# A change to a kernel

A Trainium2 kernel in raw Bass. Each change is traced through the code before it is run; then its result is given, and at the end why.

## The inputs

The reference program's inputs, by name, type and shape:

~~~text
x: float32 [4, 256, 256]
fside_BxS2xS2_0: float32 [4, 256, 256]
ctx_1024: float32 [4, 256, 128]
L0_attn_w_kv_a: float32 [256, 320]
L0_attn_q_a_gamma: float32 [192]
L0_attn_w_qb: float32 [192, 3072]
L0_attn_kv_a_gamma: float32 [64]
L0_attn_w_kvb: float32 [64, 4096]
L0_attn_w_o: float32 [2048, 256]
L0_ffn_router_w: float32 [32, 256]
L0_ffn_e_bias: float32 [32]
L0_ffn_W_gate: float32 [32, 256, 128]
L0_ffn_W_up: float32 [32, 256, 128]
L0_ffn_W_down: float32 [32, 128, 256]
L0_ffn_shared_gate: float32 [256, 256]
L0_ffn_shared_up: float32 [256, 256]
L0_ffn_shared_down: float32 [256, 256]
~~~

## The kernel

This version passes the check below. Parts that the changes do not touch are left out, as marked.

~~~python
from contextlib import ExitStack
import concourse.bass as bass
from concourse import mybir
ALU = mybir.AluOpType
ACT = mybir.ActivationFunctionType
AX = mybir.AxisListType
F32 = mybir.dt.float32
BF16 = mybir.dt.bfloat16
U32 = mybir.dt.uint32
P = 128
B, S, D = 4, 256, 256
NT = B * S // P
NJ = S // P
KD = D // P
NH, DN, DR, DV, QL, KL = 16, 128, 64, 128, 192, 64
DQK = KL + DR
HC = 4
GH = 4
NHU = B * NH
E, TOPK, NG, TKG = 32, 4, 8, 3
EG = E // NG
CAP = 40
SLOTS = E * CAP
NS = SLOTS // P
XG = 4
NG_E = E // XG
XR = 64
NPAIR = E // 2
W_TOK, W_WT, W_EX = D, D + 1, D + 1 + TOPK
XW = D + 1 + 2 * TOPK
NZ = 10
MIXED = (5, 6, 7)
FINISH = ("combine", 0), ("mix", 5), ("combine", 1), ("mix", 6), ("combine", 2), ("combine", 3), ("mix", 7), (
    "combine", 4)
I = 128
WE = 2 * KD * I + D
SM_SCALE = 1.0 / float(DN + DR) ** 0.5
EPS_LN, EPS_RMS, EPS_Q, QMAX = 1e-5, 1e-6, 1e-6, 127.0
ROUND = 12582912.0
NOSLOT = 4096.0
BANK_S, BANK_PT, BANK_O, BANK_Q, BANK_W = 0, 2, 3, 4, 5
NBANK = 8
PT_DVE = 0
C_ID, C_MASK, C_TRI, C_COS, C_SIN, C_I32, C_I8, C_SLOT0 = 0, 128, 256, 384, 512, 640, 672, 680
C_TOKEN = 712
NCONST = C_TOKEN + NT
C_EXPERT, C_MIXED = NCONST, NCONST + NPAIR
NLATE = NPAIR + len(MIXED) * P
SLOTS_A, SLOTS_B, SLOTS_C = 9, 10, 5
NHOME = SLOTS_A + SLOTS_B + SLOTS_C
CROSS_AND_ROUTE = (
# ... lines 52 to 56 left out
EVEN_SLOT = ("scores", 0, "norm", 1, "q", "probsT", 2, "qT", 3)
ODD_SLOT = ("norm", "scores", "rope", 0, "probsT", 1, "pv", 2, 3)
Y_AT, WX_AT, WX_FIRST = 19, 55, 11
PREP_AT = (5, 12)
FRONT_AT, FRONT_GAPS, FRONT_NEXT = (6, 36, 50), (0, 2, 5, 8), 4
FILL = (
# ... lines 63 to 71 left out
SCATTER_AFTER = ("x_qscale", "x_round", "x_qT", "x_mm", "x_smooth2", "x_scale2", "x_back2", "x_qscale2")
# ... lines 73 to 81 left out
    for p, at in zip((6, 7), PREP_AT):
# ... lines 83 to 85 left out
    for b, at in zip((1, 2, 3), FRONT_AT):
# ... lines 87 to 95 left out
    def late(kind, b):
        return ("scatter", b, int(kind[7:])) if kind.startswith("scatter") else (kind, b)
# ... lines 98 to 101 left out
        at = 4 * NH * (b + 1) + Y_AT
# ... lines 103 to 172 left out
ITEMS = {
# ... lines 174 to 186 left out
        self.at = {}
# ... lines 188 to 190 left out
        for step in steps:
# ... lines 192 to 205 left out
def decoder_layer(nc, x, fside, ctx_w, w_kv_a, q_gamma, w_qb, kv_gamma, w_kvb, w_o, router_w, e_bias,
# ... lines 207 to 209 left out
    xp_dram = nc.dram_tensor("expert_rows", (SLOTS, XW), F32, kind="Internal").ap()
    y_dram = nc.dram_tensor("expert_out", (E * XR, D), F32, kind="Internal").ap()
    with ExitStack() as stack:
        def sb(name, shape, dt=F32):
            return stack.enter_context(nc.sbuf_tensor(name, shape, dt))
        def sem(name):
            return stack.enter_context(nc.semaphore(name))
        psum = stack.enter_context(nc.psum_tensor("psum", [P, NBANK, 512], F32))
# ... lines 218 to 223 left out
        ones_bf = sb("ones_bf16", [P, P], BF16)
        xres = sb("x_residual", [P, NT, D])
        neg_half = sb("neg_half", [P, 1])
        pos_half = sb("pos_half", [P, 1])
        gam_q = sb("gamma_q", [P, QL])
        gam_kv = sb("gamma_kv", [P, KL])
        bias_e = sb("e_bias", [P, E])
        w_mo = sb("w_folded_out", [P, NH // 2, D])
        fs = sb("fside", [P, B, 2, D])
        cx = sb("ctx", [P, B, 2, I])
        rwT = sb("router_wT", [P, KD, E])
        shT = sb("shared_wT", [P, 3, KD, D])
        reg_a = sb("region_a", [P, 6912])
        reg_b = sb("region_b", [P, 8192])
        reg_c = sb("region_c", [P, 4096])
        reg_g = sb("region_g", [P, 4096])
        reg_h = sb("region_h", [P, 4096])
        wq0 = reg_a[:, 0:NH * DN].rearrange("p (h m) -> p h m", h=NH)
        wkq = reg_a[:, 2048:6144].rearrange("p (h m) -> p h m", h=NH)
        wo = reg_b[:, 0:4096].rearrange("p (h d) -> p h d", h=NH)
        qT = reg_b[:, 4096:6144].rearrange("p (c h t) -> p c h t", c=2, h=HC)
        wf0 = reg_c[:, 0:2048].rearrange("p (h m) -> p h m", h=NH)
        wf1 = reg_c[0:64, 2048:4096].rearrange("p (h m) -> p h m", h=NH)
        oT = reg_g[:, :].rearrange("p (b i t) -> p b i t", b=2, i=NH // 2)
        xpT = reg_g[:, 0:KD * (SLOTS + XR - CAP)].rearrange("p (k s) -> p k s", k=KD)
        kv = reg_h[:, 0:1024].rearrange("p (t m) -> p t m", t=NT)
        kT = reg_h[:, 1024:2048].rearrange("p (b m) -> p b m", b=B)
        qn0 = reg_h[:, 2048:3072].rearrange("p (t m) -> p t m", t=NT)
        qn1 = reg_h[0:64, 3072:4096].rearrange("p (t m) -> p t m", t=NT)
        rows = reg_h[:, 0:NS * D].rearrange("p (i d) -> p i d", i=NS)
        def ybuf(g):
            o = (NS * D + g * 2 * D) % (NG_E * 2 * D)
            return reg_h[:, o:o + 2 * D]
        def home(e):
            s = e % NHOME
            if s < SLOTS_A:
                r, o = reg_a, s * WE
            elif s < SLOTS_A + SLOTS_B:
                r, o = reg_b, (s - SLOTS_A) * WE
            else:
                r, o = reg_c, (s - SLOTS_A - SLOTS_B) * WE
            return r[:, o:o + WE]
        def gate_up_of(e):
            return home(e)[:, 0:2 * KD * I].rearrange("p (k m) -> p k m", k=KD)
        def down_of(e):
            return home(e)[:, 2 * KD * I:WE]
# ... lines 270 to 283 left out
        sq = reg_r[:, 1408:1664]
        qn = reg_r[:, 1664:1664 + 2 * QL].rearrange("p (i m) -> p i m", i=2)
        qa = reg_r[:, 0:1024].rearrange("p (i d) -> p i d", i=4)
        gu = reg_r[:, 1024:2048].rearrange("p (i d) -> p i d", i=4)
# ... lines 288 to 311 left out
        rden = sb("rden", [P, B, 3])
        sm = sb("smooth", [P, B, 36])
        qb = sb("q_bf16", [P, 4, D], BF16)
        qTs = sb("qT_bf16", [P, 4, D], BF16)
# ... lines 316 to 325 left out
        ohp = reg_rt[:, 2 * NJ * E:2 * NJ * E + 256]
        chosen = sb("chosen", [P, NT, E], BF16)
        slotf = sb("slot_f32", [P, 4, NJ * TOPK])
        scat = sb("slot_scatter", [P, NT, TOPK], U32)
        gath = sb("slot_gather", [P, NT, TOPK], U32)
        wtok = sb("token_weights", [P, NT, TOPK])
        h3T_flat = h3T[:].rearrange("p b k t -> p (b k t)")
        shw = h3T_flat[:, 0:1536].rearrange("p (i o d) -> p i o d", i=3, o=2)
        gbuf = reg_b[:, 0:2048].rearrange("p (n d) -> p n d", n=8)
        ld = {k: sem("ld_" + k) for k in ("consts", "x0", "x1", "x2", "x3", "wkva", "gam", "fs", "cx", "rw", "sh", "bias", "late", "meta")}
        ld_fold = [sem(f"ld_fold{i}") for i in range(2)]
        ld_rope_cols = [sem(f"ld_rope_cols{i}") for i in range(2)]
        ld_experts = [sem(f"ld_experts{g}") for g in range(E // XG)]
        ld_rows = [sem(f"ld_rows{i}") for i in range(NS // 2)]
        bank_filled = [sem(f"bank_filled{k}") for k in range(NBANK)]
        bank_emptied = [sem(f"bank_emptied{k}") for k in range(NBANK)]
        names = """consts_ready halves_ready zeros_ready padding_ready meta_zeroed onehot_ready
            ln_stats ln_rstd h_ready squares_ready rms_ready lat_ready
            scores_ready max_ready exp_done probs_normed probsT_done probsT_copied heads_done heads_copied
            rope_parts rope_added ratio_ready smooth_root smooth_ready scaledT_w inv_ready q_ready gate_tanh
            ratio2_ready smooth_root2 smooth_ready2 scaledT_a scaledT_c inv2_ready q2_ready
            chosen_ready weights_ready slots_ready gather_ready shared_tanh xp_zeroed expert_tanh combined out_stored
            dve_chain pool_chain""".split()
        sg = {n: sem(n) for n in names}
        scattered = [sem(f"scattered{b}") for b in range(B)]
        y_stored = [sem(f"y_stored{g}") for g in range(NG_E)]
        gathered = [sem(f"gathered{i}") for i in range(8)]
        block = stack.enter_context(nc.Block())
        def c_(o, n):
            return cst[:, o:o + n]
        ident = c_(C_ID, P)
        def bank(item):
            return psum[:, ring.at[item][0], :]
        def wait_empty(eng, item):
            k, before, _, _ = ring.at[item]
            if before:
                eng.wait_ge(bank_emptied[k], before)
        def wait_filled(eng, item):
            k, _, filled, _ = ring.at[item]
            eng.wait_ge(bank_filled[k], filled)
        def wait_emptied(eng, item):
            k, _, _, after = ring.at[item]
            eng.wait_ge(bank_emptied[k], after)
        def fills(ins, item):
            ins.then_inc(bank_filled[ring.at[item][0]], 1)
        def empties(ins, item):
            ins.then_inc(bank_emptied[ring.at[item][0]], 1)
        step_no = {}
        for step in steps:
            kind = "ln" if step[0] in ("ln1_stats", "x_stats", "r_stats") else step[0]
            step_no[step] = sum(1 for k in step_no.values() if k[0] == kind), kind
            step_no[step] = (kind, step_no[step][0])
        def nth(*step):
            return step_no[step][1]
        q_order = [step for step in steps if step[0] == "qT"]
        @block.sync
        def _(sp):
            def load_expert(e):
                s = ld_experts[e // XG]
                w = gate_up_of(e)
                sp.dma_start(w[:, :, 0:I], w_gate[e].rearrange("(k p) i -> p k i", p=P)).then_inc(s, 16)
                sp.dma_start(w[:, :, I:], w_up[e].rearrange("(k p) i -> p k i", p=P)).then_inc(s, 16)
                sp.dma_start(down_of(e), w_down[e]).then_inc(s, 16)
# ... lines 389 to 392 left out
            sp.dma_start(gam_q[:], q_gamma.partition_broadcast(P)).then_inc(ld["gam"], 16)
            sp.dma_start(gam_kv[:], kv_gamma.partition_broadcast(P)).then_inc(ld["gam"], 16)
            wqh = w_qb.rearrange("p (h m) -> p h m", h=NH)
            kvh = w_kvb.rearrange("p (h m) -> p h m", h=NH)
            woh = w_o.rearrange("(h p) d -> p h d", p=P)
            for i in range(2):
                hs = slice(i * NH // 2, (i + 1) * NH // 2)
                sp.dma_start(wkq[0:KL, hs], kvh[:, hs]).then_inc(ld_fold[i], 16)
                sp.dma_start(wq0[:, hs], wqh[0:P, hs, 0:DN]).then_inc(ld_fold[i], 16)
                sp.dma_start(wkq[KL:P, hs, 0:DN], wqh[P:QL, hs, 0:DN]).then_inc(ld_fold[i], 16)
                sp.dma_start(wo[:, hs], woh[:, hs]).then_inc(ld_fold[i], 16)
                sp.dma_start(wf0[:, hs, KL:], wqh[0:P, hs, DN:]).then_inc(ld_rope_cols[i], 16)
                sp.dma_start(wf1[:, hs, KL:], wqh[P:QL, hs, DN:]).then_inc(ld_rope_cols[i], 16)
            sp.dma_start(xres[:, 2:4, :], xt[1]).then_inc(ld["x1"], 16)
            sp.dma_start(xres[:, 4:6, :], xt[2]).then_inc(ld["x2"], 16)
            sp.dma_start(xres[:, 6:8, :], xt[3]).then_inc(ld["x3"], 16)
            sp.dma_start(fs[:], fside.rearrange("b (o p) d -> p b o d", p=P)).then_inc(ld["fs"], 16)
            sp.dma_start(cx[:], ctx_w.rearrange("b (o p) i -> p b o i", p=P)).then_inc(ld["cx"], 16)
            sp.dma_start(rw[0:E, :], router_w).then_inc(ld["rw"], 16)
            sp.dma_start(bias_e[:], e_bias.partition_broadcast(P)).then_inc(ld["bias"], 16)
            for i, w in enumerate((sh_gate, sh_up, sh_down)):
                sp.dma_start(shw[:, i], w.rearrange("(o p) d -> p o d", p=P)).then_inc(ld["sh"], 16)
            sp.wait_ge(sg["zeros_ready"], 1)
            xz = xp_dram.rearrange("(p a) d -> p (a d)", p=P)
            n = SLOTS * XW // P // NZ
            for i in range(NZ):
                sp.dma_start(xz[:, n * i:n * (i + 1)], zeros[:, 0:n]).then_inc(sg["xp_zeroed"], 16)
            for p in range(NH // 2):
                wait_emptied(sp, ("prepM", p))
            for e in range(SLOTS_A + 5):
                load_expert(e)
            wait_filled(sp, ("fused", NT - 1))
            for e in range(SLOTS_A + 8, SLOTS_A + SLOTS_B):
                load_expert(e)
# ... lines 427 to 432 left out
            wait_emptied(sp, ("h2", B - 1))
            sp.wait_ge(sg["meta_zeroed"], 1)
            sp.dma_start(late, consts[:, NCONST:NCONST + NLATE]).then_inc(ld["late"], 16)
            for b in range(B):
# ... lines 437 to 445 left out
            def store_outputs(i):
                wait_emptied(sp, ("dn", i))
                sp.dma_start(yv[:, 2 * i:2 * i + 2, :], ybuf(i).rearrange("p (i d) -> p i d", i=2)
                             ).then_inc(y_stored[i], 16)
# ... lines 450 to 458 left out
            for i, (_, t) in enumerate(FINISH):
                sp.wait_ge(sg["combined"], i + 1)
                sp.dma_start(ov[:, t, :], xres[:, t, :]).then_inc(sg["out_stored"], 16)
            sp.wait_ge(sg["out_stored"], 16 * NT)
        @block.tensor
        def _(pe):
            def mm(out_, lhsT, rhs, first=True, last=True):
                return nc.tensor.matmul(out_, lhsT, rhs, start=first, stop=last)
            def mm_halves(out_, lhsT, rhs, first=True, last=True):
                h = P // 2
                mm(out_[0:h], lhsT[:, 0:h], rhs, first, last)
                return mm(out_[h:P], lhsT[:, h:P], rhs, first, last)
            def turn(out_, in_, idn=None):
                return nc.tensor.transpose(out_, in_, ident if idn is None else idn)
            def bf(item):
                return bank(item).bitcast(BF16)
            for step in steps:
# ... lines 476 to 478 left out
                elif kind == "hT":
                    t, = a
                    pe.wait_ge(sg["h_ready"], nth("ln1_stats", t // NJ) + 1)
                    wait_empty(pe, step)
                    for k in range(KD):
# ... lines 484 to 495 left out
                elif kind == "latT":
# ... lines 497 to 500 left out
                    turn(bank(step)[:, P:2 * P], kv[:, t, :])
                    fills(turn(bank(step)[0:64, 2 * P:3 * P], qn[:, t % 2, P:QL]), step)
                elif kind == "prepT":
                    h, = a
                    if h % (NH // 2) == 0:
                        pe.wait_ge(ld_fold[h // (NH // 2)], 16 * 4)
                    wait_empty(pe, step)
                    turn(bank(step)[:, 0:P], wq0[:, h, :])
                    turn(bank(step)[:, P:2 * P], wkq[:, h, 0:DN])
                    fills(turn(bank(step)[:, 256:320], wkq[0:KL, h, DN:], ident[0:KL, 0:KL]), step)
                elif kind == "prepM":
                    p, = a
# ... lines 513 to 515 left out
                    for i in range(2):
                        w = wT[:, (2 * p + i) % 4, :]
                        wkT = w[:, P:P + KL]
                        mm_halves(bank(step)[:, i * KL:(i + 1) * KL], w[:, 0:P], wkT)
                        mm(bank(step)[0:64, 128 + i * KL:128 + (i + 1) * KL], w[:, P + KL:2 * P], wkT)
                    for i in range(2):
                        last = mm(bank(step)[i * KL:(i + 1) * KL, 256:512], wT[:, (2 * p + i) % 4, 256:320], wo[:, 2 * p + i, :])
                    fills(last, step)
                elif kind == "q":
                    t, c = a
                    if t < NJ:
                        for p in range(HC * c // 2, HC * (c + 1) // 2):
                            wait_emptied(pe, ("prepM", p))
                        pe.wait_ge(ld_rope_cols[HC * c // (NH // 2)], 32)
                    wait_emptied(pe, ("latT", t))
                    wait_empty(pe, step)
                    mm(bank(step), qn0[:, t, :], wf0[:, HC * c:HC * (c + 1), :], True, False)
                    fills(mm(bank(step), qn1[:, t, :], wf1[:, HC * c:HC * (c + 1), :], False, True), step)
                elif kind == "qT":
                    u = nth(*step)
                    pe.wait_ge(sg["rope_added"], u + 1)
                    wait_empty(pe, step)
                    for i in range(HC):
                        last = turn(bank(step)[:, i * P:(i + 1) * P], qs[:, u % 2, i * P:(i + 1) * P])
                    fills(last, step)
                elif kind == "attention":
                    for k in range(BANK_Q):
                        pe.wait_ge(bank_emptied[k], ring.before_attention[k])
                    pe.wait_ge(sg["consts_ready"], 1)
                elif kind == "scores":
                    hn, = a
                    b, n = hn // NH, hn % NH
                    if n == 0:
                        for j in range(NJ):
                            wait_emptied(pe, ("latT", NJ * b + j))
                    if n % HC == 0:
                        for j in range(NJ):
                            wait_emptied(pe, ("qT", NJ * b + j, n // HC))
                    if hn >= 2:
                        pe.wait_ge(sg["exp_done"], hn - 1)
                    o = psum[:, BANK_S + hn % 2, :]
                    q = qT[:, (hn // HC) % 2, n % HC, :]
                    mm(o[:, 0:P], id_bf[:], mask_bf[:], True, False)
                    mm(o[0:64, 0:64], q[:, 0:64], kT[:, b, 0:64], False, True)
                    mm(o[64:P, 0:P], q[:, 64:P], kT[:, b, 0:P], False, True)
                    mm(o[:, P:3 * P], q[:, P:2 * P], kT[:, b, :], True, False)
                    mm(o[:, 2 * P:3 * P], id_bf[:], mask_bf[:], False, True).then_inc(sg["scores_ready"], 1)
                elif kind == "probsT":
                    hn, = a
                    pe.wait_ge(sg["probs_normed"], hn + 1)
                    if hn >= 1:
                        pe.wait_ge(sg["probsT_copied"], hn)
                    for i in range(3):
                        last = turn(ps_pt[:, i * P:(i + 1) * P], probs[:, hn % 4, i * P:(i + 1) * P])
                    last.then_inc(sg["probsT_done"], 1)
                elif kind == "pv":
                    pr, = a
                    b = pr // (NH // 2)
                    pe.wait_ge(sg["probsT_copied"], 2 * pr + 2)
                    if pr % 2 == 0 and pr:
                        pe.wait_ge(sg["heads_copied"], pr // 2)
                    c0 = (pr % 2) * S
                    for i in range(2):
                        mm(ps_o[i * KL:(i + 1) * KL, c0:c0 + S], kv[:, 2 * b, 0:KL],
                           probsT[:, (2 * pr + i) % 4, 0:2 * P], True, False)
                    for i in range(2):
                        last = mm(ps_o[i * KL:(i + 1) * KL, c0 + P:c0 + S], kv[:, 2 * b + 1, 0:KL],
                                  probsT[:, (2 * pr + i) % 4, 2 * P:3 * P], False, True)
                    last.then_inc(sg["heads_done"], 1)
                elif kind == "tail":
# ... lines 586 to 588 left out
                elif kind in ("y_first", "y_last"):
                    t, = a
                    item = ("y", t)
                    n = NH // 2 - 2
                    quads = (NH // GH) * (t // NJ) + (NH // GH - 1 if kind == "y_first" else NH // GH)
                    pe.wait_ge(sg["heads_copied"], quads)
# ... lines 595 to 634 left out
                elif kind == "x_T":
                    b, = a
                    item = ("xT", b)
                    pe.wait_ge(sg["h_ready"], nth("x_stats", b) + 1)
                    wait_empty(pe, item)
                    for k in range(KD):
# ... lines 641 to 657 left out
                elif kind == "x_qT":
                    b, = a
                    item = ("xqT", b)
                    pe.wait_ge(sg["q_ready"], b + 1)
                    wait_empty(pe, item)
                    for i in range(4):
                        for k in range(KD):
                            o = (i // 2) * 512 + k * 256 + (i % 2) * P
                            last = turn(bf(item)[:, o:o + P], qb[:, i, k * P:(k + 1) * P], id_bf[:])
                    fills(last, item)
                    item = ("xb", b)
                    wait_empty(pe, item)
                    for j in range(NJ):
                        last = mm_halves(bank(item)[:, j * P:(j + 1) * P],
                                         sm[:, b, 10 + j:11 + j].broadcast_to([P, P]), ident)
                    fills(last, item)
                elif kind == "x_mm":
                    b, = a
                    item = ("h1", b)
                    wait_emptied(pe, ("xqT", b))
                    wait_empty(pe, item)
                    f = qTs[:].rearrange("p a d -> p (a d)")
                    for oh_ in range(2):
                        for k in range(KD):
                            w0 = 512 + k * 256 + oh_ * P
                            last = mm(bank(item)[:, oh_ * 256:(oh_ + 1) * 256], f[:, w0:w0 + P],
                                      f[:, k * 256:(k + 1) * 256], k == 0, k == KD - 1)
                    fills(last, item)
# ... lines 686 to 695 left out
                elif kind == "x_qT2":
                    b, = a
                    item = ("aqT", b)
                    pe.wait_ge(sg["q2_ready"], b + 1)
                    wait_empty(pe, item)
                    f = qb[:].rearrange("p a d -> p (a d)")
                    for i in range(4):
                        last = turn(bf(item)[:, i * P:(i + 1) * P], f[:, i * P:(i + 1) * P], id_bf[:])
                    fills(last, item)
                    item = ("wb", b)
                    wait_empty(pe, item)
                    for o in range(2):
                        last = mm_halves(bank(item)[:, o * P:(o + 1) * P],
                                         sm[:, b, 25 + o:26 + o].broadcast_to([P, P]), ident)
                    fills(last, item)
                elif kind == "x_mm2":
                    b, = a
                    item = ("h2", b)
                    wait_emptied(pe, ("aqT", b))
                    wait_empty(pe, item)
                    f = qTs[:].rearrange("p a d -> p (a d)")
                    for j in range(NJ):
                        last = mm(bank(item)[:, j * 256:(j + 1) * 256], f[:, j * P:(j + 1) * P], f[:, 256:512])
                    fills(last, item)
                elif kind == "r_T":
                    b, = a
                    item = ("h3T", b)
                    pe.wait_ge(sg["h_ready"], nth("r_stats", b) + 1)
                    wait_empty(pe, item)
                    for k in range(KD):
# ... lines 726 to 729 left out
                elif kind == "r_logit":
# ... lines 731 to 735 left out
                    for j in range(NJ):
                        for k in range(KD):
                            last = mm_halves(bank(item)[:, j * E:(j + 1) * E], h3T[:, b, k, j * P:(j + 1) * P],
                                      rwT[:, k, :], k == 0, k == KD - 1)
                    fills(last, item)
# ... lines 741 to 784 left out
                elif kind == "gate_up":
# ... lines 786 to 790 left out
                    if g == 0:
                        pe.wait_ge(sg["padding_ready"], 1)
                    wait_empty(pe, item)
                    for pair in range(XG // 2):
# ... lines 795 to 801 left out
                elif kind == "mix":
                    t, = a
                    pe.wait_ge(sg["onehot_ready"], NPAIR)
                    wait_emptied(pe, ("dn", NG_E - 1))
                    wait_empty(pe, step)
# ... lines 807 to 818 left out
                elif kind == "down":
# ... lines 820 to 823 left out
                    for pair in range(XG // 2):
                        for side in range(2):
                            e = g * XG + 2 * pair + side
                            c0 = pair * P + side * XR
                            last = mm(bank(item)[side * XR:(side + 1) * XR, pair * 256:(pair + 1) * 256],
                                      hET[:, g % 2, c0:c0 + XR], down_of(e))
                    fills(last, item)
        @block.scalar
        def _(act):
            def copy(out_, in_, scale=1.0):
                return nc.scalar.activation(out_, in_, ACT.Copy, scale=scale)
            for step in steps:
                kind, a = step[0], step[1:]
                if kind == "hT":
                    t, = a
                    wait_filled(act, step)
                    if t >= 2:
                        wait_filled(act, ("fused", t - 2))
                    empties(copy(hT_f[:, t % 2, :], bank(step)[:, 0:256]), step)
                elif kind == "fused":
                    t, = a
                    wait_filled(act, step)
                    if t >= 1:
                        act.wait_ge(sg["squares_ready"], t)
                        act.wait_ge(sg["lat_ready"], t)
                    nc.scalar.activation(sq[:, 0:QL], bank(step)[:, 0:QL], ACT.Square, scale=float(QL) ** -0.5,
                                         accum_out=ssq[:, t, 0:1])
                    nc.scalar.activation(sq[:, QL:QL + KL], bank(step)[:, QL:QL + KL], ACT.Square,
                                         scale=float(KL) ** -0.5, accum_out=ssq[:, t, 1:2]
                                         ).then_inc(sg["squares_ready"], 1)
                    empties(copy(fused_s, bank(step)[:, 0:QL + KL + DR]), step)
                elif kind == "latT":
                    t, = a
                    wait_filled(act, step)
                    copy(qn0[:, t, :], bank(step)[:, 0:P])
                    copy(kT[:, t // 2, (t % 2) * P:(t % 2 + 1) * P], bank(step)[:, P:2 * P])
                    empties(copy(qn1[:, t, :], bank(step)[0:64, 2 * P:3 * P]), step)
                elif kind == "prepT" and a[0] % 2 == 0:
                    h, = a
                    wait_filled(act, step)
                    if h >= 4:
                        wait_filled(act, ("prepM", h // 2 - 2))
                    empties(copy(wT[:, h % 4, :], bank(step)[:, 0:320]), step)
                elif kind == "q":
                    t, c = a
                    u = nth(*step)
                    wait_filled(act, step)
                    if u >= 2:
                        wait_filled(act, q_order[u - 2])
                    if u >= 2:
                        act.wait_ge(sg["rope_added"], u - 1)
                    empties(copy(qs[:, u % 2], bank(step), SM_SCALE), step)
                elif kind == "qT":
                    t, c = a
                    b = t // NJ
                    wait_filled(act, step)
                    C = (NH // HC) * b + c
                    if C >= 2:
                        act.wait_ge(sg["scores_ready"], HC * (C - 1))
                    empties(copy(qT[:, C % 2, :, (t % 2) * P:(t % 2 + 1) * P],
                                 bank(step).rearrange("p (h m) -> p h m", h=HC)), step)
                elif kind == "scores":
# ... lines 886 to 894 left out
                elif kind == "probsT" and a[0] % 2 != PT_DVE:
                    hn, = a
                    act.wait_ge(sg["probsT_done"], hn + 1)
                    if hn >= 4:
                        act.wait_ge(sg["heads_done"], hn // 2 - 1)
                    copy(probsT[:, hn % 4, :], ps_pt[:, 0:384]).then_inc(sg["probsT_copied"], 1)
                elif kind == "pv" and a[0] % 2 == 1:
                    pr, = a
# ... lines 903 to 960 left out
                elif kind == "x_scale2":
                    b, = a
                    act.wait_ge(sg["smooth_ready2"], b + 1)
                    wait_filled(act, ("xs", b))
                    copy(xsT[:, 0:256], gu[:, 3, :], sm[:, b, 22:23]).then_inc(sg["scaledT_a"], 1)
                elif kind == "x_qscale2":
                    b, = a
# ... lines 968 to 1027 left out
        def _(dve):
            v = nc.vector
            chain = [0]
            def link(ins):
                chain[0] += 1
                ins.then_inc(sg["dve_chain"], 1)
                dve.wait_ge(sg["dve_chain"], chain[0])
            def ln_stats(tag, b):
                for j in range(NJ):
                    link(v.bn_stats(stats[:, j, :], xres[:, NJ * b + j, :]))
                for j in range(NJ):
                    last = v.bn_aggr(mv[:, tag, NJ * b + j, :], stats[:, j, :])
                last.then_inc(sg["ln_stats"], 1)
            def ln_normalise(tag, b, i, dst):
                dve.wait_ge(sg["ln_rstd"], i + 1)
                for j in range(NJ):
                    t = NJ * b + j
                    last = v.tensor_scalar(dst(j), xres[:, t, :], mv[:, tag, t, 0:1], rstd[:, tag, t:t + 1],
                                           ALU.subtract, ALU.mult)
                last.then_inc(sg["h_ready"], 1)
            for step in steps:
                kind, a = step[0], step[1:]
                if kind == "setup":
                    v.memset(zeros, 0.0).then_inc(sg["zeros_ready"], 1)
                    link(v.memset(ones_bf[:], 1.0))
                elif kind == "ln1_stats":
# ... lines 1054 to 1056 left out
                elif kind == "ln1_norm":
# ... lines 1058 to 1062 left out
                    if b == 0:
                        dve.wait_ge(ld["consts"], 16)
                        v.tensor_copy(id_bf[:], ident)
                        v.tensor_copy(mask_bf[:], c_(C_MASK, P))
                        v.tensor_copy(tri_bf[:], c_(C_TRI, P)).then_inc(sg["consts_ready"], 1)
                elif kind == "latents":
                    t, = a
# ... lines 1070 to 1073 left out
                    if t >= 2:
                        wait_filled(dve, ("latT", t - 2))
                    v.scalar_tensor_tensor(qn[:, t % 2, :], fused_s[:, 0:QL], rrms[:, t, 0:1], gam_q[:],
                                           ALU.mult, ALU.mult)
                    v.scalar_tensor_tensor(kv[:, t, 0:KL], fused_s[:, QL:QL + KL], rrms[:, t, 1:2], gam_kv[:],
                                           ALU.mult, ALU.mult)
                    if t >= 1:
                        dve.wait_ge(sg["lat_ready"], t)
                    kp = fused_s[:, QL + KL:QL + KL + DR]
                    o = (t % NJ) * DR
                    v.tensor_tensor(kr[:, 0, :], kp, c_(C_COS + o, DR), ALU.mult)
                    link(v.tensor_tensor(kr[:, 1, :].rearrange("p (two x) -> p two x", two=2)[:, ::-1, :],
                                         kp.rearrange("p (two x) -> p two x", two=2),
                                         c_(C_SIN + o, DR).rearrange("p (two x) -> p two x", two=2), ALU.mult))
                    v.tensor_tensor(kv[:, t, KL:], kr[:, 0, :], kr[:, 1, :], ALU.add).then_inc(sg["lat_ready"], 1)
                elif kind == "prepT" and a[0] % 2 == 1:
                    h, = a
                    wait_filled(dve, step)
                    if h >= 4:
                        wait_filled(dve, ("prepM", h // 2 - 2))
                    empties(v.tensor_copy(wT[:, h % 4, :], bank(step)[:, 0:320]), step)
                elif kind == "prepM":
                    p, = a
                    wait_filled(dve, step)
                    pb = bank(step)
                    v.tensor_copy(wf0[:, 2 * p:2 * p + 2, 0:KL], pb[:, 0:128].rearrange("p (h m) -> p h m", h=2))
                    v.tensor_copy(wf1[:, 2 * p:2 * p + 2, 0:KL],
                                  pb[0:64, 128:256].rearrange("p (h m) -> p h m", h=2))
                    empties(v.tensor_copy(w_mo[:, p, :], pb[:, 256:512]), step)
                elif kind == "rope":
                    t, c = a
                    u = nth(*step)
                    wait_emptied(dve, ("q",) + a)
                    if u >= 2:
                        dve.wait_ge(sg["rope_added"], u - 1)
                    o = (t % NJ) * DR
                    qp = qs[:, u % 2].rearrange("p (h m) -> p h m", h=HC)[:, :, KL:]
                    v.tensor_tensor(
                        qr[:, u % 2].rearrange("p (h two x) -> p h two x", h=HC, two=2)[:, :, ::-1, :],
                        qp.rearrange("p h (two x) -> p h two x", two=2),
                        c_(C_SIN + o, DR).rearrange("p (o two x) -> p o two x", o=1, two=2
                                                    ).broadcast_to([P, HC, 2, DR // 2]), ALU.mult)
                    v.tensor_tensor(qp, qp,
                                    c_(C_COS + o, DR).rearrange("p (o x) -> p o x", o=1).broadcast_to([P, HC, DR]),
                                    ALU.mult).then_inc(sg["rope_parts"], 1)
                elif kind == "norm":
# ... lines 1120 to 1126 left out
                elif kind == "scores":
                    hn, = a
                    dve.wait_ge(sg["scores_ready"], hn + 1)
                    s = psum[:, BANK_S + hn % 2, :]
                    v.tensor_reduce(nmax[:, hn, 0:1], s[:, 0:P], AX.X, ALU.max, negate=True)
                    v.tensor_reduce(nmax[:, hn, 1:2], s[:, P:3 * P], AX.X, ALU.max, negate=True
                                    ).then_inc(sg["max_ready"], 1)
                elif kind == "probsT":
# ... lines 1135 to 1140 left out
                elif kind == "y_add":
# ... lines 1142 to 1145 left out
                    if t == NT - 1:
                        v.memset(xpT[:, :, SLOTS:], 0.0).then_inc(sg["padding_ready"], 1)
                elif kind == "wx":
                    b, = a
# ... lines 1150 to 1174 left out
                elif kind == "x_smooth":
                    b, = a
                    dve.wait_ge(sg["smooth_root"], b + 1)
                    link(v.tensor_scalar(sm[:, b, 6:8], sm[:, b, 4:6], EPS_Q, None, ALU.max))
                    v.reciprocal(sm[:, b, 8:10], sm[:, b, 6:8]).then_inc(sg["smooth_ready"], 1)
                    wait_emptied(dve, ("fsT", b))
                    if b >= 1:
# ... lines 1182 to 1186 left out
                elif kind == "x_back":
# ... lines 1188 to 1194 left out
                    link(v.tensor_scalar(sm[:, b, 10:14], sm[:, b, 10:14], EPS_Q, 1.0 / QMAX, ALU.max, ALU.mult))
                    v.reciprocal(sm[:, b, 14:18], sm[:, b, 10:14]).then_inc(sg["inv_ready"], 1)
                elif kind == "x_round":
                    b, = a
# ... lines 1199 to 1221 left out
                elif kind == "x_smooth2":
                    b, = a
                    dve.wait_ge(sg["smooth_root2"], b + 1)
                    link(v.tensor_scalar(sm[:, b, 21:22], sm[:, b, 20:21], EPS_Q, None, ALU.max))
                    v.reciprocal(sm[:, b, 22:23], sm[:, b, 21:22]).then_inc(sg["smooth_ready2"], 1)
                    wait_filled(dve, ("ws", b))
                    v.tensor_scalar(wsT[:, 0:256], cxT[:], sm[:, b, 21:22], None, ALU.mult
                                    ).then_inc(sg["scaledT_c"], 1)
                elif kind == "x_back2":
# ... lines 1231 to 1235 left out
                    link(v.tensor_scalar(sm[:, b, 23:27], sm[:, b, 23:27], EPS_Q, 1.0 / QMAX, ALU.max, ALU.mult))
                    v.reciprocal(sm[:, b, 27:31], sm[:, b, 23:27]).then_inc(sg["inv2_ready"], 1)
                elif kind == "x_round2":
                    b, = a
# ... lines 1240 to 1245 left out
                elif kind == "x_mm2":
# ... lines 1247 to 1257 left out
                    if b == B - 1:
                        v.memset(meta, 0.0).then_inc(sg["meta_zeroed"], 1)
                elif kind == "r_stats":
                    b, = a
# ... lines 1262 to 1380 left out
                    empties(v.scalar_tensor_tensor(es[:, 1, :], es[:, 0, :], 1.0, bank(("sg", b)),
                                                   ALU.add, ALU.mult), ("sg", b))
# ... lines 1383 to 1423 left out
                elif kind == "onehot":
# ... lines 1425 to 1427 left out
                    v.tensor_scalar(onehot[:, i, :], late[:, NPAIR:], meta[:, i, 0:1], wsel[:, TOPK, i:i + 1],
                                    ALU.is_equal, ALU.mult).then_inc(sg["onehot_ready"], 1)
                elif kind == "mix":
                    t, = a
# ... lines 1432 to 1449 left out
        def _(pool):
            g = nc.gpsimd
            chain = [0]
            def link(ins):
                chain[0] += 1
                ins.then_inc(sg["pool_chain"], 1)
                pool.wait_ge(sg["pool_chain"], chain[0])
            for step in steps:
                kind, a = step[0], step[1:]
                if kind == "setup":
                    g.memset(neg_half[:], -0.5).then_inc(sg["halves_ready"], 1)
                    g.memset(pos_half[:], 0.5).then_inc(sg["halves_ready"], 1)
                    pool.wait_ge(sg["halves_ready"], 2)
                elif kind in ("ln1_stats", "x_stats", "r_stats"):
                    b, = a
                    tag = ("ln1_stats", "x_stats", "r_stats").index(kind)
                    tt = slice(NJ * b, NJ * (b + 1))
                    pool.wait_ge(sg["ln_stats"], nth(*step) + 1)
                    link(g.tensor_scalar(vtmp[:, tag, tt], mv[:, tag, tt, 1], EPS_LN, None, ALU.add))
                    g.tensor_tensor(rstd[:, tag, tt], vtmp[:, tag, tt], neg_half[:].broadcast_to([P, NJ]), ALU.pow
                                    ).then_inc(sg["ln_rstd"], 1)
                elif kind == "fused":
                    t, = a
                    pool.wait_ge(sg["squares_ready"], t + 1)
                    link(g.tensor_scalar(weps[:, t, :], ssq[:, t, :], EPS_RMS, None, ALU.add))
                    g.tensor_tensor(rrms[:, t, :], weps[:, t, :], neg_half[:].broadcast_to([P, 2]), ALU.pow
                                    ).then_inc(sg["rms_ready"], 1)
                elif kind == "rope":
                    u = nth(*step)
                    pool.wait_ge(sg["rope_parts"], u + 1)
                    qp = qs[:, u % 2].rearrange("p (h m) -> p h m", h=HC)[:, :, KL:]
                    g.tensor_tensor(qp, qp, qr[:, u % 2].rearrange("p (h x) -> p h x", h=HC), ALU.add
                                    ).then_inc(sg["rope_added"], 1)
                elif kind == "x_T":
                    b, = a
                    pool.wait_ge(sg["ratio_ready"], b + 1)
                    g.tensor_tensor(sm[:, b, 4:6], sm[:, b, 2:4], pos_half[:].broadcast_to([P, 2]), ALU.pow
                                    ).then_inc(sg["smooth_root"], 1)
                elif kind == "x_gate":
                    b, = a
                    pool.wait_ge(sg["ratio2_ready"], b + 1)
                    g.tensor_tensor(sm[:, b, 20:21], sm[:, b, 19:20], pos_half[:], ALU.pow
                                    ).then_inc(sg["smooth_root2"], 1)
                elif kind == "r_choose":
                    b, = a
                    pool.wait_ge(sg["chosen_ready"], b + 1)
                    h = h3[:, b % 2]
                    g.tensor_copy(h[:, :, W_TOK:W_WT], c_(C_TOKEN + NJ * b, NJ).rearrange("p (j o) -> p j o", o=1))
                    link(g.tensor_copy(h[:, :, W_EX:], tif[:]))
                elif kind == "scatter":
                    b, i = a
                    if i == 0:
                        pool.wait_ge(sg["slots_ready"], b + 1)
                        if b == 0:
                            pool.wait_ge(sg["xp_zeroed"], 16 * NZ)
                    j, k = i // TOPK, i % TOPK
                    g.indirect_dma_start(
# ... lines 1507 to 1509 left out
                elif kind == "gather":
                    t, = a
                    if t == 0:
                        pool.wait_ge(sg["gather_ready"], B)
                        for i in range(NG_E):
                            pool.wait_ge(y_stored[i], 16)
                    if t >= 2:
                        pool.wait_ge(sg["combined"], FINISH.index(("combine", t - 2)) + 1)
                    for k in range(TOPK):
                        n = (t % 2) * TOPK + k
                        g.indirect_dma_start(
                            out=gbuf[:, n, :], out_offset=None, in_=y_dram,
                            in_offset=bass.IndirectOffsetOnAxis(ap=gath[:, t, k:k + 1], axis=0),
                            bounds_check=E * XR - 1, oob_is_err=False).then_inc(gathered[n], 16)
def shape_constants():
    import numpy as np
# ... lines 1526 to 1544 left out
_INS = ['x', 'fside_BxS2xS2_0', 'ctx_1024', 'L0_attn_w_kv_a', 'L0_attn_q_a_gamma', 'L0_attn_w_qb',
        'L0_attn_kv_a_gamma', 'L0_attn_w_kvb', 'L0_attn_w_o', 'L0_ffn_router_w', 'L0_ffn_e_bias', 'L0_ffn_W_gate',
        'L0_ffn_W_up', 'L0_ffn_W_down', 'L0_ffn_shared_gate', 'L0_ffn_shared_up', 'L0_ffn_shared_down']
def kernel(**inputs):
# ... lines 1549 to 1556 left out
    for name, a in given.items():
        arrays[f"in_{name}_dram"] = a
        args.append(nc.dram_tensor(f"in_{name}_dram", a.shape, _mybir.dt.from_np(a.dtype), kind="ExternalInput").ap())
    args.append(nc.dram_tensor("out_0_dram", (B, S, D), F32, kind="ExternalOutput").ap())
# ... lines 1561 to 1564 left out
~~~

## The check

Each version is built for the chip and then run in the instruction-level simulator with its race detector on. The run must end, and the outputs must be finite and agree with the reference within bounds. A version can fail by a data race, a semaphore race, a deadlock, NaN or inf, wrong values, a read of memory that it has not written, or a refusal by the build. The simulator fills memory that was never written with NaN and refuses most reads of bytes that still belong to an earlier tile.

## Change 1, to the kernel above

~~~diff
--- before.py
+++ after.py
@@ -243,13 +243,13 @@
         wo = reg_b[:, 0:4096].rearrange("p (h d) -> p h d", h=NH)
         qT = reg_b[:, 4096:6144].rearrange("p (c h t) -> p c h t", c=2, h=HC)
         wf0 = reg_c[:, 0:2048].rearrange("p (h m) -> p h m", h=NH)
-        wf1 = reg_c[0:64, 2048:4096].rearrange("p (h m) -> p h m", h=NH)
+        wf1 = reg_c[:, 2048:4096].rearrange("p (h m) -> p h m", h=NH)
         oT = reg_g[:, :].rearrange("p (b i t) -> p b i t", b=2, i=NH // 2)
         xpT = reg_g[:, 0:KD * (SLOTS + XR - CAP)].rearrange("p (k s) -> p k s", k=KD)
         kv = reg_h[:, 0:1024].rearrange("p (t m) -> p t m", t=NT)
         kT = reg_h[:, 1024:2048].rearrange("p (b m) -> p b m", b=B)
         qn0 = reg_h[:, 2048:3072].rearrange("p (t m) -> p t m", t=NT)
-        qn1 = reg_h[0:64, 3072:4096].rearrange("p (t m) -> p t m", t=NT)
+        qn1 = reg_h[:, 3072:4096].rearrange("p (t m) -> p t m", t=NT)
         rows = reg_h[:, 0:NS * D].rearrange("p (i d) -> p i d", i=NS)
         def ybuf(g):
             o = (NS * D + g * 2 * D) % (NG_E * 2 * D)
@@ -339,7 +339,7 @@
         ld_rows = [sem(f"ld_rows{i}") for i in range(NS // 2)]
         bank_filled = [sem(f"bank_filled{k}") for k in range(NBANK)]
         bank_emptied = [sem(f"bank_emptied{k}") for k in range(NBANK)]
-        names = """consts_ready halves_ready zeros_ready padding_ready meta_zeroed onehot_ready
+        names = """consts_ready halves_ready zeros_ready tail_rows_zero padding_ready meta_zeroed onehot_ready
             ln_stats ln_rstd h_ready squares_ready rms_ready lat_ready
             scores_ready max_ready exp_done probs_normed probsT_done probsT_copied heads_done heads_copied
             rope_parts rope_added ratio_ready smooth_root smooth_ready scaledT_w inv_ready q_ready gate_tanh
@@ -402,7 +402,7 @@
                 sp.dma_start(wkq[KL:P, hs, 0:DN], wqh[P:QL, hs, 0:DN]).then_inc(ld_fold[i], 16)
                 sp.dma_start(wo[:, hs], woh[:, hs]).then_inc(ld_fold[i], 16)
                 sp.dma_start(wf0[:, hs, KL:], wqh[0:P, hs, DN:]).then_inc(ld_rope_cols[i], 16)
-                sp.dma_start(wf1[:, hs, KL:], wqh[P:QL, hs, DN:]).then_inc(ld_rope_cols[i], 16)
+                sp.dma_start(wf1[0:KL, hs, KL:], wqh[P:QL, hs, DN:]).then_inc(ld_rope_cols[i], 16)
             sp.dma_start(xres[:, 2:4, :], xt[1]).then_inc(ld["x1"], 16)
             sp.dma_start(xres[:, 4:6, :], xt[2]).then_inc(ld["x2"], 16)
             sp.dma_start(xres[:, 6:8, :], xt[3]).then_inc(ld["x3"], 16)
@@ -527,6 +527,8 @@
                         for p in range(HC * c // 2, HC * (c + 1) // 2):
                             wait_emptied(pe, ("prepM", p))
                         pe.wait_ge(ld_rope_cols[HC * c // (NH // 2)], 32)
+                    if nth(*step) == 0:
+                        pe.wait_ge(sg["tail_rows_zero"], 2)
                     wait_emptied(pe, ("latT", t))
                     wait_empty(pe, step)
                     mm(bank(step), qn0[:, t, :], wf0[:, HC * c:HC * (c + 1), :], True, False)
@@ -556,8 +558,7 @@
                     o = psum[:, BANK_S + hn % 2, :]
                     q = qT[:, (hn // HC) % 2, n % HC, :]
                     mm(o[:, 0:P], id_bf[:], mask_bf[:], True, False)
-                    mm(o[0:64, 0:64], q[:, 0:64], kT[:, b, 0:64], False, True)
-                    mm(o[64:P, 0:P], q[:, 64:P], kT[:, b, 0:P], False, True)
+                    mm(o[:, 0:P], q[:, 0:P], kT[:, b, 0:P], False, True)
                     mm(o[:, P:3 * P], q[:, P:2 * P], kT[:, b, :], True, False)
                     mm(o[:, 2 * P:3 * P], id_bf[:], mask_bf[:], False, True).then_inc(sg["scores_ready"], 1)
                 elif kind == "probsT":
@@ -668,8 +669,8 @@
                     item = ("xb", b)
                     wait_empty(pe, item)
                     for j in range(NJ):
-                        last = mm_halves(bank(item)[:, j * P:(j + 1) * P],
-                                         sm[:, b, 10 + j:11 + j].broadcast_to([P, P]), ident)
+                        last = mm(bank(item)[:, j * P:(j + 1) * P],
+                                  sm[:, b, 10 + j:11 + j].broadcast_to([P, P]), ident)
                     fills(last, item)
                 elif kind == "x_mm":
                     b, = a
@@ -705,8 +706,8 @@
                     item = ("wb", b)
                     wait_empty(pe, item)
                     for o in range(2):
-                        last = mm_halves(bank(item)[:, o * P:(o + 1) * P],
-                                         sm[:, b, 25 + o:26 + o].broadcast_to([P, P]), ident)
+                        last = mm(bank(item)[:, o * P:(o + 1) * P],
+                                  sm[:, b, 25 + o:26 + o].broadcast_to([P, P]), ident)
                     fills(last, item)
                 elif kind == "x_mm2":
                     b, = a
@@ -857,7 +858,7 @@
                     wait_filled(act, step)
                     copy(qn0[:, t, :], bank(step)[:, 0:P])
                     copy(kT[:, t // 2, (t % 2) * P:(t % 2 + 1) * P], bank(step)[:, P:2 * P])
-                    empties(copy(qn1[:, t, :], bank(step)[0:64, 2 * P:3 * P]), step)
+                    empties(copy(qn1[0:KL, t, :], bank(step)[0:64, 2 * P:3 * P]), step)
                 elif kind == "prepT" and a[0] % 2 == 0:
                     h, = a
                     wait_filled(act, step)
@@ -1097,7 +1098,7 @@
                     wait_filled(dve, step)
                     pb = bank(step)
                     v.tensor_copy(wf0[:, 2 * p:2 * p + 2, 0:KL], pb[:, 0:128].rearrange("p (h m) -> p h m", h=2))
-                    v.tensor_copy(wf1[:, 2 * p:2 * p + 2, 0:KL],
+                    v.tensor_copy(wf1[0:KL, 2 * p:2 * p + 2, 0:KL],
                                   pb[0:64, 128:256].rearrange("p (h m) -> p h m", h=2))
                     empties(v.tensor_copy(w_mo[:, p, :], pb[:, 256:512]), step)
                 elif kind == "rope":
@@ -1460,6 +1461,8 @@
                     g.memset(neg_half[:], -0.5).then_inc(sg["halves_ready"], 1)
                     g.memset(pos_half[:], 0.5).then_inc(sg["halves_ready"], 1)
                     pool.wait_ge(sg["halves_ready"], 2)
+                    g.memset(reg_c[KL:P, 2048:4096], 0.0).then_inc(sg["tail_rows_zero"], 1)
+                    g.memset(reg_h[KL:P, 3072:4096], 0.0).then_inc(sg["tail_rows_zero"], 1)
                 elif kind in ("ln1_stats", "x_stats", "r_stats"):
                     b, = a
                     tag = ("ln1_stats", "x_stats", "r_stats").index(kind)
~~~

### Trace

1. The hunks, in order.
- `wf1` and `qn1` widen from partitions 0:64 to 0:128 of `reg_c[:, 2048:4096]` and `reg_h[:, 3072:4096]`.
- New semaphore `tail_rows_zero`.
- The rope-column DMA writes `wf1[0:KL, hs, KL:]` on `ld_rope_cols`.
- PE waits `tail_rows_zero >= 2` at the first "q" step.
- "scores": two matmuls become one, `o[:, 0:P]` from `q[:, 0:P]` and `kT[:, b, 0:P]`, banks 0 and 1.
- "xb" and "wb": `mm_halves` becomes `mm`.
- The ScalarE copy writes `qn1[0:KL, t, :]`; the VectorE copy writes `wf1[0:KL, ...]`.
- Two GpSimd memsets zero partitions 64:128 of both ranges, each adding 1 to `tail_rows_zero`.

2. Shapes. `wf1` is [128, 16, 128] and `qn1` is [128, 8, 128]. The DMA source `wqh[P:QL, hs, DN:]` is 64 × 8 × 64, and `wf1[0:KL, hs, KL:]` is 64 × 8 × 64. The ScalarE copy goes from `bank(step)[0:64, 2 * P:3 * P]` to 64 × 128. The VectorE copy goes from `pb[0:64, 128:256]` as 64 × 2 × 64 to the same shape. The three printed writers touch the bytes they touched before.

3. The "q" matmul: `mm(bank(step), qn1[:, t, :], wf1[:, HC * c:HC * (c + 1), :], False, True)`. The contraction is now 128 on both operands, M = 128, N = 4 × 128 = 512, one bank. Is any byte read unwritten? For t = 0, c = 0 it reads `reg_h` columns 3072:3200 and `reg_c` columns 2048:2560. For t = 7, c = 3 it reads 3968:4096 and 3584:4096. Partitions 0:64 come from step 2's writers, under the unchanged waits on "latT", "prepM" and `ld_rope_cols`. Partitions 64:128 lie wholly inside the two memset ranges. Both operands are zero there, so the extra terms are 0 × 0 and the sum keeps its value.

4. `tail_rows_zero`. Two increments exist, each attached to its memset. The only wait is for 2, which needs both, so no other mix of increments meets it. `nth` counts "q" steps from 0, so the wait falls once, ahead of the first "q" matmul; later ones sit behind it in PE's stream. Can it hang? Before the memsets GpSimd waits only on `halves_ready >= 2`, which it supplies itself. The order of `steps` is built in lines left out; the passing code's `neg_half` reads already need "setup" early. The semaphore total grows by one: 14 + 2 + 2 + 8 + 5 + 16 + 48 names + 4 + 8 + 8 = 115.

5. The memsets as instructions. The operands are SBUF, fp32, 64 partitions from 64, which GpSimd may write. The Trainium skill ("GPSIMD Engine Reference") warns that consecutive Pool instructions are no barrier between cores. The two memsets write different tensors and read nothing. The preceding memsets are finished by the `halves_ready` wait. The following `tensor_scalar` works on `vtmp` and `mv`. No printed Pool instruction reads the zeroed bytes.

6. Does an early writer meet the memsets? In `reg_c`, `wf0` holds columns 0:2048, and the `wf1` DMA and copy hold partitions 0:64. In `reg_h`, `kv`, `kT` and `qn0` end at column 3072. All are disjoint from the zeroed blocks by column or by partition. Lines 270 to 283, 288 to 311 and 316 to 325, where further views such as `zeros` and `wT` are defined, are left out.

7. Later owners of the zeroed bytes. With WE = 768, `home(e)` for s = 19..23 takes `reg_c` offsets 0, 768, 1536, 2304, 3072, up to 3840. Experts 21, 22, 23 overlap columns 2048:3840 on all 128 partitions. The printed loads cover e = 0..13 (after "prepM" is emptied) and e = 17, 18 (after `("fused", NT - 1)` is filled). Those homes lie in `reg_a` and `reg_b`, not in the zeroed blocks. The `reg_c` loads are in lines left out. They overwrite `wf0` and `wf1[0:64]`, so they have to be ordered after the last "q" matmul, the same instruction that now reads partitions 64:128. That matmul is behind the wait for 2, which orders the memset ahead as well.

8. In `reg_h`, `rows` spans 0:2560. `ybuf(g)` starts at (2560 + 512 g) mod 4096: g = 0 at 2560, g = 1 at 3072, g = 2 at 3584, g = 3 at 0, g = 7 at 2048. Groups 1 and 2 overlap the zeroed block. They hold results of the "down" matmuls, which PE issues after all "q" steps; the Trainium skill ("TensorE: Matmul & The Clock Gate") states that matmuls start and end in program order. The chain from memset to wait to "q" to "dn" orders them.

9. "scores" accumulation. `mm(o[:, 0:P], id_bf, mask_bf, True, False)` clears the bits of the bank in four quadrants and sets columns 0:128. The merged matmul, start false, adds onto columns 0:128 in all partitions. `mm(o[:, P:3 * P], ..., True, False)` then clears bits but leaves data, and overwrites 128:384. The last matmul adds the mask to 256:384. For hn = 0, 31 and 63 the banks are 0, 1 and 1, with waits untouched. The removed lines carried no wait or increment; `scores_ready` stays on the last matmul.

10. Values. The new part is rows 0:64 × columns 64:128, which held the mask alone and now holds mask plus score. Could the row maximum or the exponent shift? The old code skipped that block and was right, so the block is fully masked. Rows 64:128 already received mask plus score over masked entries, and so did all of columns 256:384, with correct results. The mask constant is in `shape_constants`, left out, but it is one tile for all these uses. The operands `q[:, 0:P]` and `kT[:, b, 0:P]` cover the bytes the two old matmuls read together.

11. "xb" and "wb". The stationary operand is `sm[...].broadcast_to([P, P])`, fp32, with column step 0 over 128 columns. Is the wider load legal? The Trainium skill ("TensorE: Matmul & The Clock Gate") ties the column-step limit to fast weight load, which excludes fp32, and step 0 is within its range anyway. Each matmul has start and stop set and writes its own 128 columns: 0:128, then 128:256. The second clear leaves the first result's data. `fills(last, item)` follows the final matmul, one increment as before.

12. Weighing. No printed line shows a fault. The riskiest new access is the read of partitions 64:128 of `qn1` and `wf1`, closed by `pe.wait_ge(sg["tail_rows_zero"], 2)` and the full-range memsets. The remaining risk is an unprinted view that shares those partitions, or an unprinted load into `reg_c`. The version is expected to pass.

Verdict before the run: it passes the check (chance of passing: 85 in 100).

### Result

The version failed with a data race.

~~~text
RaceCondition: Serialization hazard (Pool instruction with Q7 core 0 writing SBUF partitions 64-79 then Pool instruction with Q7 core 4 writing SBUF partitions 64-79): the earlier instruction is Pool instruction #8 and engine Pool is only synchronized with Pool instructions through #6 when the current instruction issues; two Q7 cores both reading, or both writing, the same 16 SBUF partitions at the same time can corrupt data and hang the Pool engine (seen on trn2 hardware). Make the Pool engine wait for the earlier instruction's completion before it issues the current one.
Earlier instruction:
I-5291 :  PL Memset out=[dt.float32@region_h_set+265216:[[4096, 64], [1, 1024]]] mode=Const constant=0  update:S[tail_rows_zero]++1
Current instruction:
I-5293 :  PL TensorScalarPtr wait:S[ln_stats]>=1 out=[dt.float32@var_eps_set:[[24, 128], [1, 2]]] in=[dt.float32@mean_var_set+1:[[48, 128], [2, 2]], 0.00001] op0=AluOpType.add reverse0=False op1=AluOpType.bypass reverse1=False apply_transpose=False is_tensor_scalar_addr=False is_scalar_tensor_tensor=False is_tensor_tensor_scan=False negate_second_output=False  update:S[pool_chain]++1
~~~

## Trying a fix

Two GpSimd instructions let different Q7 cores write partitions 64-79 with no wait between them. Cores are counted from the operand's start partition. The added `g.memset(reg_h[KL:P, 3072:4096], 0.0)`, instruction #8, starts at 64, so core 0 writes 64-79. The next compute instruction, `link(g.tensor_scalar(vtmp[...], ...))`, starts at 0, so core 4 writes 64-79. It waits only for `ln_stats`; GpSimd's knowledge of itself stops at #6, from `halves_ready`. Different tensors do not help, since the hazard concerns partitions. A repair can make GpSimd wait for both memsets before anything starting at 0. PE's wait does not hold GpSimd. Between the memsets no wait is needed: both start at 64. Waiting right after them covers every successor, and no other printed Pool compute starts off partition 0.

~~~diff
--- before.py
+++ after.py
@@ -1464,4 +1464,5 @@
                     g.memset(reg_c[KL:P, 2048:4096], 0.0).then_inc(sg["tail_rows_zero"], 1)
                     g.memset(reg_h[KL:P, 3072:4096], 0.0).then_inc(sg["tail_rows_zero"], 1)
+                    pool.wait_ge(sg["tail_rows_zero"], 2)
                 elif kind in ("ln1_stats", "x_stats", "r_stats"):
                     b, = a
~~~

The new wait needs both increments of `tail_rows_zero`, so memsets #7 and #8 are complete before the first `tensor_scalar` issues. Both increments come from earlier instructions on the same engine that wait for nothing further, so no deadlock follows, and PE's wait for 2 keeps its count. The preceding memsets are already closed by `halves_ready`. What remains is a fault that the first hid, most likely an unprinted view on the zeroed bytes; the printed ranges show none. Chance of passing: 90 in 100.

The patched version passed the check.

The run confirms the cause: with the added wait the race is gone and no second fault shows. It was not run on a chip. The wait cures the fault, since GpSimd now finishes both memsets before any later instruction of its own. It gives up only their overlap with later Pool work and keeps all of the change. No run tested the `reg_c` memset's exposure alone. No other printed place needs mending.

## Why change 1 failed

The rule comes from the message: two Q7 cores both reading, or both writing, the same 16 SBUF partitions at once is a hazard, even when the tensors differ.

In the passing kernel the setup memsets cover 128 partitions, as the next Pool instruction does, and `pool.wait_ge(sg["halves_ready"], 2)` completes them first.

The message reports corruption and hangs seen on trn2, if the two writes overlap in time.

The trace in hindsight. Step 5 reached the right pair and closed it wrongly: "The following `tensor_scalar` works on `vtmp` and `mv`. No printed Pool instruction reads the zeroed bytes." It assumed that disjoint bytes make consecutive Pool instructions independent. It never asked which core serves which partitions when an instruction starts at partition 64.

The printed code showed the signs. The memsets use `KL:P` while the next Pool instruction covers all 128 partitions. Only PE waits on `tail_rows_zero`. The memsets above them are followed by a Pool wait on `halves_ready`, and the new ones had none until the patched version.

Step 12's "No printed line shows a fault" is false, and it ranked the PE read as the riskiest access. Its "The remaining risk is an unprinted view that shares those partitions, or an unprinted load into `reg_c`" is false too, since the pair of Pool instructions is printed. The counts hold: 115 semaphores in step 4, and the `home` and `ybuf` offsets in steps 7 and 8.

To carry over. When a change makes GpSimd compute instructions start at different partitions, count the cores from each operand's start partition. Where two different cores would both read, or both write, the same 16 partitions, even in different tensors, check that a wait or an explicit drain on Pool orders the earlier instruction's completion before the later one issues. This holds whichever of the two starts at partition 0, and also when other instructions stand between them. A wait on another engine alone does not supply that order.
